# A change to a kernel

A Trainium2 kernel in raw Bass. Each change is traced through the code before it is run; then its result is given, and at the end why.

## The inputs

From the reference program:

~~~python
kernel_name = 'mk_adj_ffn_d1_adj_r2_e00a68'
~~~

The reference program's inputs, by name, type and shape:

~~~text
x: float32 [10000, 128]
adj: float32 [10000, 10000]
L0_gnn_item_feat: float32 [10000, 128]
L0_gnn_W_item: float32 [128, 128]
L0_gnn_b_item: float32 [128]
L0_gnn_W_user: float32 [128, 128]
L0_gnn_b_user: float32 [128]
L0_ffn_gate_w: float32 [128, 8]
L0_ffn_gate_b: float32 [8]
L0_ffn_w1: float32 [8, 128, 512]
L0_ffn_b1: float32 [8, 512]
L0_ffn_w2: float32 [8, 512, 128]
L0_ffn_b2: float32 [8, 128]
~~~

## The kernel

This version passes the check below. Parts that the changes do not touch are left out, as marked.

~~~python
import concourse.bass as bass
from concourse import mybir
from contextlib import ExitStack
P = 128
T = 10000
N = 10000
D = 128
E = 8
F = 512
FC = F // P
C = 1563
EPS = 1e-5
U = 500
NB = T // U
TP = 125
TJ = U // TP
KT = N // P
REST = N - KT * P
CT = 2
# ... lines 20 to 34 stand in the diff
STORE_LAG = 3
PROB, TOKEN, XN, W = 128, 129, 130, 258
NATS = 4
NOWHERE = 1 << 20
# ... lines 39 to 45 stand in the diff
    ALU, ACT, AX = mybir.AluOpType, mybir.ActivationFunctionType, mybir.AxisListType.X
    slots = nc.dram_tensor("slots", (EMPTY + TAIL, W), f32, kind="Internal").ap()
    x_v = x.rearrange("(u p j) d -> u p j d", p=TP, j=TJ)
    out_v = out.rearrange("(u p j) d -> u p j d", p=TP, j=TJ)
    y_all = nc.dram_tensor("y_all", (E, P, CP), f32, kind="Internal").ap()
    def rows_at(first, n):
        rows = slots[bass.ds(first, n * ROWS), :] if type(first) is not int else slots[first:first + n * ROWS, :]
        return rows.rearrange("(k p) w -> p k w", p=ROWS)
    def wait_alone(engine, semaphore, value):
        if type(value) is not int:
            engine.compute_val(value)
        engine.wait_ge(consts_in, 32)
        engine.wait_ge(semaphore, value)
    def stream(ctx, cst, wgt):
        def sb(name, shape, dt=f32):
            return ctx.enter_context(nc.sbuf_tensor(name, shape, dt))
        def pb(name, shape):
            return ctx.enter_context(nc.psum_tensor(name, shape, f32))
        def sem(name):
            return ctx.enter_context(nc.semaphore(name))
        h_hi = sb("h_hi", [P, (KT + 1) * D], f32r)
        h_lo = sb("h_lo", [P, (KT + 1) * D], f32r)
        raw = [sb(f"raw{i}", [P, CT * U]) for i in range(RAW)]
# ... lines 69 to 71 left out
        early = sb("early", [P, max(4 * CT * P, max(GROUPS) * W)])
        itm = [early[:, i * CT * P:(i + 1) * CT * P] for i in range(4)]
        fill = early[0:ROWS, 0:max(GROUPS) * W].rearrange("p (k w) -> p k w", w=W)
        b_part = [sb(f"b_part{i}", [PARTS, D], bf16) for i in range(PARTS)]
        b_left = [sb(f"b_left{i}", [PARTS, D]) for i in range(PARTS - 1)]
        b_sum = [sb(f"b_sum{i}", [PARTS, D]) for i in range(PARTS - 1)]
# ... lines 78 to 85 stand in the diff
        mv2 = sb("mv2", [TP, TJ, 2])
        std1 = sb("std1", [TP, TJ])
        std2 = sb("std2", [TP, TJ])
        rstd1 = sb("rstd1", [TP, TJ])
        rstd2 = sb("rstd2", [TP, TJ])
        xn1 = sb("xn1", [TP, TJ, D])
# ... lines 92 to 100 left out
        prob = sb("prob", [TP, TJ, E])
        cand = sb("cand", [TP, TJ, E])
        cmax = sb("cmax", [TP, TJ])
        onehot = sb("onehot", [TP, TJ, E])
        rowsum = sb("rowsum", [TP, E])
        carry = sb("carry", [TP, E])
        before = sb("before", [TP, TJ, E])
        over = sb("over", [TP, TJ, E])
        where = sb("where", [TP, TJ, E])
        slot = sb("slot", [TP, TJ])
        slot_i = sb("slot_i", [TP, TJ], i32)
        tok = sb("tok", [TP, TJ])
        most = sb("most", [TP, 1])
        most_i = sb("most_i", [TP, 1], i32)
        tail_i = sb("tail_i", [1, E], i32)
        unused = sb("unused", [1, E, BLOCKS])
        acc = [pb(f"acc{i}", [P, U]) for i in range(2)]
        ps_r = pb("ps_r", [TP, TJ, D])
        ps_x1 = pb("ps_x1", [P, U])
        ps_x2 = pb("ps_x2", [P, U])
        ps_l = pb("ps_l", [TP, 64])
        ps_h = [pb(f"ps_h{i}", [P, CT * D]) for i in range(2)]
        zeroed, empty_set, fill_set = sem("zeroed"), sem("empty_set"), sem("fill_set")
        carried, tail_ready = sem("carried"), sem("tail_ready")
        raw_full = [sem(f"raw_full{i}") for i in range(RAW)]
        rest_full = sem("rest_full")
        itm_full = [sem(f"itm_full{i}") for i in range(4)]
        x_full = [sem(f"x_full{i}") for i in range(2)]
        hi_ready, lo_ready, chunk_done, user_added = sem("hi_ready"), sem("lo_ready"), sem("chunk_done"), sem("user_added")
# ... lines 130 to 152 stand in the diff
            return raw[c % RAW][:] if c < FULL else raw_rest[:]
        block = ctx.enter_context(nc.Block())
        @block.sync
        def _(sp):
            sp.dma_start(cst[:], const).then_inc(consts_in, 16)
            sp.dma_start(wgt[:], weights).then_inc(consts_in, 16)
# ... lines 159 to 162 left out
            def body(u, par):
                first = type(u) is int and u == 0
                if not (type(u) is int and u < 2):
                    sp.wait_ge(x1_ready, u - 1)
                sp.dma_start(xin[par][:], x_v[u]).then_inc(x_full[par], 16)
                for c in range(FULL):
                    if first:
                        load_item(c)
                    if not (first and c < RAW):
                        sp.wait_ge(lo_ready, u * CHUNKS + (c - RAW + 1))
                    row, at = c * CT // PER_ROW, c * CT % PER_ROW
                    sp.dma_start(raw[c % RAW][:], adj_main[u, row, :, at * U:(at + CT) * U]).then_inc(raw_full[c % RAW], 16)
                    if c == 10:
                        if first:
                            sp.wait_ge(zeroed, 1)
                        else:
                            sp.wait_ge(lo_ready, u * CHUNKS)
                        sp.dma_start(raw_rest[0:REST, :], adj_rest[u, :, :]).then_inc(rest_full, 16)
                    if c == 6 and not (type(u) is int and u < 2):
                        store_x1(u - 2)
                    if type(u) is int and u == 1 and c == 12:
                        sp.wait_ge(fill_set, 2)
                        sp.dma_start(rows_at(EMPTY, max(GROUPS)), fill).then_inc(empty_set, 16)
            def store_x1(v):
                wait_alone(sp, most_ready, v + 1)
# ... lines 188 to 196 stand in the diff
                    sp.wait_ge(consts_in, 32)
                    tail = sp.value_load(tail_i[0:1, e:e + 1], min_val=0, max_val=EMPTY - TAIL)
                    sp.dma_start(rows_at(tail, max(GROUPS)), fill).then_inc(tails_set, 16)
            blocks(sp, body)
            sp.dma_start(w1r_0[:], w1[0]).then_inc(w_first, 16)
            sp.dma_start(w2r_0[:], w2[0].rearrange("(f p) d -> p f d", p=P)).then_inc(w_first, 16)
            store_x1(NB - 2)
# ... lines 204 to 210 stand in the diff
            def h_high(c):
                act.wait_ge(h_made, c + 1)
                rows, n, at = (P, CT * D, c * CT * D) if c < FULL else (REST, D, KT * D)
                nc.scalar.activation(h_hi[0:rows, at:at + n], ps_h[c % 2][0:rows, 0:n], ACT.Copy).then_inc(hhi_ready, 1)
            def split_high(u, c):
                if c < FULL:
                    loads = (FULL - c % RAW - 1) // RAW + 1
                    act.wait_ge(raw_full[c % RAW], (u * loads + (c // RAW + 1)) * 16)
                else:
                    act.wait_ge(rest_full, (u + 1) * 16)
                if not (type(u) is int and u == 0 and c < SPLIT):
                    act.wait_ge(chunk_done, u * CHUNKS + (c - SPLIT + 1))
                nc.scalar.activation(a_hi[c % SPLIT][:, 0:tiles(c) * U], source(c), ACT.Copy).then_inc(hi_ready, 1)
            def relu(v, par):
                act.wait_ge(chunk_done, (v + 1) * CHUNKS)
                if not (type(v) is int and v == 0):
                    act.wait_ge(relu_turned, v)
                nc.scalar.activation(rt[:], acc[par][:], ACT.Relu, bias=wgt[:, BUSER:BUSER + 1]).then_inc(relu_ready, 1)
# ... lines 229 to 231 left out
            def std_2(v):
                act.wait_ge(mv2_ready, v + 1)
                nc.scalar.activation(std2[:], mv2[:, :, 1], ACT.Sqrt, bias=eps[0:TP, :]).then_inc(std2_ready, 1)
            def copy_xn1t(u):
                act.wait_ge(xn1_turned, u + 1)
                if not (type(u) is int and u == 0):
                    act.wait_ge(user_added, u)
                nc.scalar.activation(xn1t[:], ps_x1[:], ACT.Copy).then_inc(xn1t_ready, 1)
            def copy_xn2t(v):
                act.wait_ge(xn2_turned, v + 1)
                if not (type(v) is int and v == 0):
                    act.wait_ge(logits_made, v)
                nc.scalar.activation(xn2t[:], ps_x2[:], ACT.Copy).then_inc(xn2t_ready, 1)
# ... lines 245 to 247 left out
            def body(u, par):
                first = type(u) is int and u == 0
                for c in range(CHUNKS):
                    split_high(u, c)
                    if first and c + 1 < CHUNKS:
                        h_high(c + 1)
                    if c == 3 and not first:
                        relu(u - 1, 1 - par)
                    if c == 13:
                        std_1(u)
                        if not first:
                            std_2(u - 1)
                    if c == 23:
                        copy_xn1t(u)
                    if c == 20 and not first:
                        copy_xn2t(u - 1)
                    if c == 26 and not first:
                        exp_(u - 1)
            act.wait_ge(consts_in, 32)
            act.wait_ge(set_up, 1)
            h_high(0)
            blocks(act, body)
            relu(NB - 1, 1)
            std_2(NB - 1)
            copy_xn2t(NB - 1)
            exp_(NB - 1)
        @block.vector
        def _(dve):
            def bias_parts():
                nc.vector.memset(ones_b[:], 1.0)
                left = wgt[0:PARTS, BITEM:BITEM + D]
                for i in range(PARTS):
                    nc.vector.tensor_copy(b_part[i][:], left).then_inc(b_step, 1)
                    dve.wait_ge(b_step, 2 * i + 1)
                    own = cst[0:PARTS, IDENT + i:IDENT + i + 1]
# ... lines 283 to 287 left out
                    elif i + 1 < PARTS:
                        nc.vector.scalar_tensor_tensor(out=b_sum[i][:], in0=b_part[i][:], scalar=own, in1=b_sum[i - 1][:],
                                                       op0=ALU.mult, op1=ALU.add).then_inc(b_step, 1)
                    if i + 1 < PARTS:
                        dve.wait_ge(b_step, 2 * i + 2)
                own = cst[0:PARTS, IDENT + PARTS - 1:IDENT + PARTS]
                for k in range(CT):
                    last = nc.vector.scalar_tensor_tensor(out=b_rows[:, k, :], in0=b_part[PARTS - 1][:], scalar=own,
                                                          in1=b_sum[PARTS - 2][:], op0=ALU.mult, op1=ALU.add)
                last.then_inc(b_ready, 1)
            nc.vector.memset(raw_rest[:], 0.0).then_inc(zeroed, 1)
            nc.vector.memset(eps[:], EPS)
            nc.vector.memset(carry[:], 0.0)
            nc.vector.memset(h_hi[:, KT * D:].bitcast(f32), 0.0)
            nc.vector.memset(h_lo[:, KT * D:].bitcast(f32), 0.0).then_inc(set_up, 1)
            dve.wait_ge(consts_in, 32)
            nc.vector.tensor_copy(tok[:], cst[0:TP, TOK0:TOK0 + TJ])
# ... lines 305 to 316 left out
            def stats_1(u, par):
                dve.wait_ge(x_full[par], (u + (2 - par)) * 8)
                for j in range(TJ):
                    last = nc.vector.bn_stats(st1[:, j, :], xin[par][:, j, :])
                last.then_inc(st1_ready, 1)
                wait_alone(dve, st1_ready, u + 1)
                for j in range(TJ):
                    last = nc.vector.bn_aggr(mv1[:, j, :], st1[:, j, :])
                last.then_inc(mv1_ready, 1)
            def norm_1(u, par):
                dve.wait_ge(std1_ready, u + 1)
                nc.vector.reciprocal(rstd1[:], std1[:]).then_inc(rstd1_ready, 1)
                dve.wait_ge(rstd1_ready, u + 1)
                if not (type(u) is int and u == 0):
                    dve.wait_ge(xn1_turned, u)
                for j in range(TJ):
                    last = nc.vector.tensor_scalar(xn1[:, j, :], xin[par][:, j, :], mv1[:, j, 0:1], rstd1[:, j:j + 1],
                                                   ALU.subtract, ALU.mult)
# ... lines 335 to 348 stand in the diff
                    last = nc.vector.bn_aggr(mv2[:, j, :], st2[:, j, :])
                last.then_inc(mv2_ready, 1)
            def norm_2(v):
                dve.wait_ge(std2_ready, v + 1)
                nc.vector.reciprocal(rstd2[:], std2[:]).then_inc(rstd2_ready, 1)
                dve.wait_ge(rstd2_ready, v + 1)
# ... lines 355 to 361 stand in the diff
                return a.unsqueeze(2).to_broadcast([TP, TJ, E])
            steps = [0]
            def step(v, instruction):
                steps[0] += 1
                instruction.then_inc(route, 1)
                dve.wait_ge(route, v * ROUTE_STEPS + steps[0])
            def gate_shift(v):
                steps[0] = 0
                dve.wait_ge(logits_made, v + 1)
                gateb = wgt[0:TP, GATEB:GATEB + TJ * E].rearrange("p (j e) -> p j e", e=E)
                step(v, nc.vector.tensor_tensor(logit[:], ps_l[:, 0:TJ * E].rearrange("p (j e) -> p j e", e=E), gateb, ALU.add))
                step(v, nc.vector.reduce_max(lmax[:], logit[:], AX))
                nc.vector.tensor_tensor(logit[:], logit[:], wide(lmax[:]), ALU.subtract).then_inc(shifted_ready, 1)
            def softmax(v):
                dve.wait_ge(exp_ready, v + 1)
# ... lines 377 to 385 stand in the diff
                step(v, nc.vector.tensor_tensor(onehot[:], cand[:], wide(cmax[:]), ALU.is_equal))
                nc.vector.reduce_sum(rowsum[:], onehot[:].rearrange("p j e -> p e j"), AX).then_inc(rowsum_ready, 1)
            def place(v):
                dve.wait_ge(counts_made, v + 1)
                step(v, nc.vector.tensor_tensor(before[:, 0, :], ps_l[:, 32:32 + E], carry[:], ALU.add))
                for j in range(1, TJ):
                    step(v, nc.vector.tensor_tensor(before[:, j, :], before[:, j - 1, :], onehot[:, j - 1, :], ALU.add))
            def address(v):
                last = nc.vector.tensor_tensor(carry[:], carry[:], ps_l[:, 40:40 + E], ALU.add)
                if type(v) is int and v == NB - 1:
                    last.then_inc(carried, 1)
                    dve.wait_ge(carried, 1)
                    nc.vector.scalar_tensor_tensor(out=tail_i[:], in0=carry[0:1, :], scalar=float(C), in1=cst[0:1, EOFF:EOFF + E],
                                                   op0=ALU.min, op1=ALU.add).then_inc(tail_ready, 1)
                nc.vector.tensor_scalar(over[:], before[:], float(C), float(NOWHERE), ALU.is_ge, ALU.mult)
# ... lines 401 to 407 stand in the diff
                nc.vector.reduce_max(most[:], carry[:], AX)
                nc.vector.reduce_sum(slot[:], where[:], AX).then_inc(summed, 1)
                dve.wait_ge(summed, v + 1)
                nc.vector.tensor_copy(slot_i[:], slot[:]).then_inc(slots_ready, 1)
                nc.vector.tensor_copy(most_i[:], most[:]).then_inc(most_ready, 1)
                assert steps[0] == ROUTE_STEPS, steps[0]
            def page_table():
                def table(o):
                    return cst[0:1, o:o + E * BLOCKS].rearrange("p (e b) -> p e b", e=E)
                nc.vector.tensor_tensor(unused[:], table(PSTART), carry[0:1, :].unsqueeze(2).to_broadcast([1, E, BLOCKS]),
                                        ALU.is_ge).then_inc(carried, 1)
                dve.wait_ge(carried, 2)
                nc.vector.scalar_tensor_tensor(out=page_i[:], in0=unused[:], scalar=float(EMPTY), in1=table(PBASE),
                                               op0=ALU.mult, op1=ALU.max).then_inc(pages_ready, 1)
            def body(u, par):
                first = type(u) is int and u == 0
                for c in range(CHUNKS):
                    split_low(u, c)
                    if first and c + 1 < CHUNKS:
                        h_low(c + 1)
                    if c == 2:
                        stats_1(u, par)
                    if c == 17:
                        norm_1(u, par)
                    if not first:
                        if c == 8:
                            add_x1(u - 1, 1 - par)
                        if c == 10:
# ... lines 436 to 442 stand in the diff
                        if c == 28:
# ... lines 444 to 454 stand in the diff
            add_x1(NB - 1, 1)
            stats_2(NB - 1)
            norm_2(NB - 1)
            gate_shift(NB - 1)
            softmax(NB - 1)
            choose(NB - 1)
            count_rows(NB - 1)
            place(NB - 1)
            address(NB - 1)
            slots_of(NB - 1)
            page_table()
        @block.tensor
        def _(pe):
            def make_h(c):
# ... lines 469 to 477 left out
                for k in range(n):
                    items = itm[c % 4][:, k * P:(k + 1) * P] if c < FULL else wgt[:, ITREST:ITREST + REST]
                    last = nc.tensor.matmul(ps_h[c % 2][0:rows, k * D:(k + 1) * D], items, wgt[:, WIT:WIT + D],
                                            start=False, stop=(k == n - 1))
                last.then_inc(h_made, 1)
            def products(u, par, c):
                if type(u) is int and u == 0:
                    pe.wait_ge(hlo_ready, c + 1)
                pe.wait_ge(lo_ready, u * CHUNKS + (c + 1))
                if c == 0 and not (type(u) is int and u < 2):
                    pe.wait_ge(relu_ready, u - 1)
                for k in range(tiles(c)):
# ... lines 490 to 492 left out
                    nc.tensor.matmul(acc[par][:], wh, hi, start=(t == 0), stop=False)
                    nc.tensor.matmul(acc[par][:], wh, lo, start=False, stop=False)
                    last = nc.tensor.matmul(acc[par][:], wl, hi, start=False, stop=(t == KT))
                last.then_inc(chunk_done, 1)
            def user_part(u, par):
                pe.wait_ge(xn1t_ready, u + 1)
                nc.tensor.matmul(acc[par][:], wgt[:, WUT:WUT + D], xn1t[:], start=False, stop=False).then_inc(user_added, 1)
            def turn_xn1(u):
                pe.wait_ge(xn1_ready, u + 1)
                for j in range(TJ):
                    last = nc.tensor.transpose(ps_x1[:, j * TP:(j + 1) * TP], xn1[:, j, :], ident[0:TP, 0:TP])
                last.then_inc(xn1_turned, 1)
            def turn_relu(v):
                pe.wait_ge(relu_ready, v + 1)
                for j in range(TJ):
                    last = nc.tensor.transpose(ps_r[:, j, :], rt[:, j * TP:(j + 1) * TP], ident)
                last.then_inc(relu_turned, 1)
# ... lines 510 to 516 stand in the diff
                for j in range(TJ):
                    last = nc.tensor.matmul(ps_l[:, j * E:(j + 1) * E], xn2t[:, j * TP:(j + 1) * TP], wgt[:, GATEW:GATEW + E],
                                            start=True, stop=True)
                last.then_inc(logits_made, 1)
            def count(v):
                pe.wait_ge(rowsum_ready, v + 1)
                nc.tensor.matmul(ps_l[:, 32:32 + E], cst[0:TP, TRI:TRI + TP], rowsum[:], start=True, stop=True)
                nc.tensor.matmul(ps_l[:, 40:40 + E], cst[0:TP, ONES:ONES + TP], rowsum[:], start=True, stop=True).then_inc(counts_made, 1)
            def body(u, par):
                first = type(u) is int and u == 0
                for c in range(CHUNKS):
                    if first and c + AHEAD < CHUNKS:
                        make_h(c + AHEAD)
                    products(u, par, c)
                    if c == 19:
                        turn_xn1(u)
                    if c == 26:
                        user_part(u, par)
                    if not first:
                        if c == 5:
                            turn_relu(u - 1)
                        if c == 17:
                            turn_xn2(u - 1)
                        if c == 21:
                            logits(u - 1)
                        if c == 30:
                            count(u - 1)
            pe.wait_ge(consts_in, 32)
            make_h(0)
            make_h(1)
            blocks(pe, body)
            turn_relu(NB - 1)
            turn_xn2(NB - 1)
            logits(NB - 1)
            count(NB - 1)
        @block.gpsimd
        def _(pool):
            def scatter(v):
# ... lines 555 to 569 stand in the diff
        def pb(name, shape):
            return ctx.enter_context(nc.psum_tensor(name, shape, f32))
        def sem(name):
            return ctx.enter_context(nc.semaphore(name))
        GC = max(GROUPS) * ROWS
        w1r = [w1r_0, sb("w1r1", [P, F])]
# ... lines 576 to 580 left out
        nat = [sb(f"nat{i}", [ROWS, BLOCKS, W]) for i in range(NATS)]
# ... lines 582 to 584 left out
        hh = [sb(f"hh{i}", [P, FC, n * ROWS], f32r) for i, n in enumerate(GROUPS)]
        hl = [sb(f"hl{i}", [P, FC, n * ROWS], f32r) for i, n in enumerate(GROUPS)]
# ... lines 587 to 594 left out
        ps_o = [pb(f"ps_o{i}", [ROWS, 4, D]) for i in range(2)]
        w_full = [sem(f"w_full{i}") for i in range(2)]
        nat_full = [sem(f"nat_full{i}") for i in range(NATS)]
        nat_first = sem("nat_first")
        whi_ready, wlo_ready, x_turned = sem("whi_ready"), sem("wlo_ready"), sem("x_turned")
        xh_ready, xl_ready, up_made, relu_done = sem("xh_ready"), sem("xl_ready"), sem("up_made"), sem("relu_done")
        hh_ready, hl_ready, down_made, yt_ready = sem("hh_ready"), sem("hl_ready"), sem("down_made"), sem("yt_ready")
        y_turned, res_ready = sem("y_turned"), sem("res_ready")
        y_stored = [sem(f"y_stored{i}") for i in range(2)]
        flagging, bad_counted = sem("flagging"), sem("bad_counted")
        written = [sem(f"written{i}") for i in range(NATS)]
        ident = cst[:, IDENT:IDENT + P]
        def each(e, body):
            for n in range(E):
                body(n, n % 2)
        def at(n, least):
            return not (type(n) is int and n < least)
        def of(e, par):
# ... lines 613 to 615 left out
        def cols(g):
            return GFIRST[g] * ROWS, GROUPS[g] * ROWS
        def ahead(e, q, g, lead, do):
            if g + lead < G:
                do(e, q, g + lead)
            elif not (type(e) is int and e == E - 1):
                do(e + 1, 1 - q, g + lead - G)
        def behind(e, q, g, lag, do):
            if g >= lag:
                do(e, q, g - lag)
            elif not (type(e) is int and e == 0):
                do(e - 1, 1 - q, g - lag + G)
        def finish(e, q, g, do):
            if type(e) is int and e == E - 1 and g > 0:
# ... lines 630 to 636 left out
        block = ctx.enter_context(nc.Block())
        @block.sync
        def _(sp):
# ... lines 640 to 644 left out
            def load_x(e):
                for g in range(G):
                    first = e == 0 and g == 0
                    if at(e, NATS):
                        sp.wait_ge(written[e % NATS], (e // NATS) * (16 * BLOCKS))
                    sp.wait_ge(pages_ready, 1)
                    page = sp.value_load(page_i[0:1, e, GFIRST[g]:GFIRST[g] + 1], min_val=0, max_val=EMPTY)
                    sp.dma_start(nat[e % NATS][:, GFIRST[g]:GFIRST[g] + GROUPS[g], :],
                                 rows_at(page, GROUPS[g])).then_inc(nat_first if first else nat_full[e % NATS], 16)
# ... lines 654 to 657 left out
            def body(e, q):
                if not (type(e) is int and e == E - 1):
                    load_x(e + 1)
                    load_w(e + 1, 1 - q)
                for g in range(G):
                    behind(e, q, g, STORE_LAG, store_y)
# ... lines 664 to 671 left out
        def _(act):
# ... lines 673 to 710 left out
            def body(e, q):
                for g in range(G):
                    relu(e, q, g)
                    ahead(e, q, g, LEAD, x_high)
                    behind(e, q, g, DOWN_LAG, y_out)
                    if g == 1 and not (type(e) is int and e == E - 1):
                        w_high(e + 1, 1 - q)
# ... lines 718 to 724 left out
        def _(dve):
# ... lines 726 to 744 left out
            def result(e, q, g):
# ... lines 746 to 751 left out
                for k in range(GROUPS[g]):
                    row = nat[e % NATS][:, GFIRST[g] + k, :]
                    last = nc.vector.scalar_tensor_tensor(out=row[:, 0:D], in0=ps_o[b][:, k, :], scalar=row[:, PROB:PROB + 1],
                                                          in1=row[:, 0:D], op0=ALU.mult, op1=ALU.add)
                last.then_inc(res_ready, 1)
            def body(e, q):
                others = not (type(e) is int and e == E - 1)
                for g in range(G):
                    ahead(e, q, g, LEAD, x_low)
                    if g == 2 and others:
                        w_low(e + 1, 1 - q)
                    soon = type(e) is int and e == E - 1 and g > 1
                    if soon:
                        finish(e, q, g, result)
                    split_h(e, g)
                    if not soon:
                        finish(e, q, g, result)
# ... lines 769 to 771 left out
            each(dve, body)
# ... lines 773 to 779 left out
            nc.vector.reduce_sum(ybads[:], ybad[:], AX).then_inc(flagging, 1)
# ... lines 781 to 783 left out
        def _(pe):
            def turn_x(e, q, g):
# ... lines 786 to 790 left out
                for k in range(GROUPS[g]):
                    last = nc.tensor.transpose(ps_x[:, k * ROWS:(k + 1) * ROWS], nat[e % NATS][:, GFIRST[g] + k, XN:W],
                                               ident[0:ROWS, 0:ROWS])
                last.then_inc(x_turned, 1)
            def up(e, q, g):
# ... lines 796 to 799 left out
                for f in range(FC):
                    if not (type(e) is int and e == 0 and g == 0):
# ... lines 802 to 807 left out
            def down(e, q, g):
                _, n = cols(g)
                pe.wait_ge(hl_ready, e * G + (g + 1))
                if not (type(e) is int and e == 0 and g == 0):
                    pe.wait_ge(yt_ready, e * G + g)
                for f in range(FC):
# ... lines 814 to 817 left out
                    last = nc.tensor.matmul(o, w2l[q][:, f, :], hi, start=False, stop=(f == FC - 1))
                last.then_inc(down_made, 1)
            def turn_y(e, q, g):
                b = g % 2
                pe.wait_ge(yt_ready, e * G + (g + 1))
                if not (type(e) is int and e == 0 and g < 2):
                    pe.wait_ge(res_ready, e * G + (g - 1))
                for k in range(GROUPS[g]):
                    last = nc.tensor.transpose(ps_o[b][:, k, :], yt[b][:, k * ROWS:(k + 1) * ROWS], ident)
                last.then_inc(y_turned, 1)
            def body(e, q):
                for g in range(G):
                    up(e, q, g)
                    ahead(e, q, g, LEAD, turn_x)
                    behind(e, q, g, DOWN_LAG, down)
                    finish(e, q, g, turn_y)
            for g in range(LEAD):
                turn_x(0, 0, g)
            each(pe, body)
# ... lines 837 to 840 left out
            nc.tensor.matmul(ps_x[0:1, 0:1], ybads[:], cst[:, ONES:ONES + 1], start=True, stop=True).then_inc(bad_counted, 1)
        @block.gpsimd
        def _(pool):
            def write(e, q, g):
                wait_alone(pool, res_ready, e * G + (g + 1))
                for k in range(GROUPS[g]):
                    row = nat[e % NATS][:, GFIRST[g] + k, :]
                    token = row.bitcast(i32)[:, TOKEN:TOKEN + 1]
                    nc.gpsimd.indirect_dma_start(out, bass.IndirectOffsetOnAxis(ap=token, axis=0), row[:, 0:D], None,
                                                 bounds_check=T - 1, oob_is_err=False).then_inc(written[e % NATS], 16)
# ... lines 851 to 856 stand in the diff
            for i in range(NATS):
                pool.wait_ge(written[i], len(range(i, E, NATS)) * (16 * BLOCKS))
    def guard(ctx, cst):
        def sb(name, shape, dt=f32):
            return ctx.enter_context(nc.sbuf_tensor(name, shape, dt))
        yb = sb("yb", [P, ROWS])
        row = sb("row", [ROWS, W])
        y = sb("y", [ROWS, D])
        above = sb("above", [ROWS, D])
        below = sb("below", [ROWS, D])
        less = sb("less", [ROWS, D])
        finite = sb("finite", [ROWS, D], i32)
        fixed = sb("fixed", [ROWS, D])
        ps = ctx.enter_context(nc.psum_tensor("ps", [ROWS, D], f32))
        loaded, turned, guarding, rewritten, block_free = [
            ctx.enter_context(nc.semaphore(n)) for n in ("loaded", "turned", "guarding", "rewritten", "block_free")]
        STEPS = 5
        def every(engine, body):
            flag = engine.value_load(not_finite[0:1, 0:1])
            with engine.If(flag > 0):
                with engine.Fori(0, E) as e:
                    with engine.Fori(0, BLOCKS) as b:
                        body(e, b, e * BLOCKS + (b + 1))
        block = ctx.enter_context(nc.Block())
        @block.sync
        def _(sp):
            def body(e, b, k):
                sp.wait_ge(block_free, k)
                sp.dma_start(yb[:], y_all[e, :, bass.ds(b * ROWS, ROWS)]).then_inc(loaded, 16)
                page = sp.value_load(page_i[0:1, e, bass.ds(b, 1)], min_val=0, max_val=EMPTY)
                sp.dma_start(row[:], slots[bass.ds(page, ROWS), :]).then_inc(loaded, 16)
            every(sp, body)
        @block.tensor
        def _(pe):
            def body(e, b, k):
                pe.wait_ge(loaded, k * 32)
                nc.tensor.transpose(ps[:], yb[:], cst[:, IDENT:IDENT + P]).then_inc(turned, 1)
            every(pe, body)
        @block.vector
        def _(dve):
            def body(e, b, k):
                def step(i, instruction):
                    instruction.then_inc(guarding, 1)
                    wait_alone(dve, guarding, k * STEPS + (i - STEPS))
                wait_alone(dve, turned, k)
                step(1, nc.vector.tensor_scalar(y[:], ps[:], row[:, PROB:PROB + 1], None, ALU.mult))
                nc.vector.tensor_scalar(above[:], y[:], 0.0, 1e4, ALU.is_gt, ALU.mult)
                nc.vector.tensor_scalar(below[:], y[:], 0.0, 1e4, ALU.is_lt, ALU.mult)
                step(2, nc.vector.tensor_tensor(less[:], y[:], y[:], ALU.subtract))
                nc.vector.tensor_scalar(finite[:], less[:], 0.0, None, ALU.is_equal)
                step(3, nc.vector.tensor_tensor(fixed[:], above[:], below[:], ALU.subtract))
                step(4, nc.vector.copy_predicated(fixed[:], finite[:], y[:]))
                step(5, nc.vector.tensor_tensor(fixed[:], fixed[:], row[:, 0:D], ALU.add))
            every(dve, body)
        @block.gpsimd
        def _(pool):
            pool.sem_inc(block_free, 1)
            def body(e, b, k):
                wait_alone(pool, guarding, k * STEPS)
                nc.gpsimd.indirect_dma_start(out, bass.IndirectOffsetOnAxis(ap=row[:].bitcast(i32)[:, TOKEN:TOKEN + 1], axis=0),
                                             fixed[:], None, bounds_check=T - 1, oob_is_err=False).then_inc(rewritten, 16)
                wait_alone(pool, rewritten, k * 16)
                pool.sem_inc(block_free, 1)
            every(pool, body)
    with ExitStack() as ctx:
        not_finite = ctx.enter_context(nc.sbuf_tensor("not_finite", [1, 1], i32))
        consts_in = ctx.enter_context(nc.semaphore("consts_in"))
# ... lines 924 to 929 stand in the diff
        cst = ctx.enter_context(nc.sbuf_tensor("cst", [P, CONST_W], f32))
        wgt = ctx.enter_context(nc.sbuf_tensor("wgt", [P, WEIGHT_W], f32))
        with ExitStack() as inner:
            stream(inner, cst, wgt)
        with ExitStack() as inner:
            experts(inner, cst, wgt)
        with ExitStack() as inner:
            guard(inner, cst)
def kernel(x, adj, L0_gnn_item_feat, L0_gnn_W_item, L0_gnn_b_item, L0_gnn_W_user, L0_gnn_b_user,
# ... lines 939 to 943 left out
    a = np.asarray(adj).reshape(NB, TP, TJ, N)
    main = np.empty((NB, KT // PER_ROW, P, PER_ROW, TJ, TP), f)
    for u in range(NB):
        t = np.ascontiguousarray(a[u].transpose(2, 1, 0))
        main[u] = t[:KT * P].reshape(KT // PER_ROW, PER_ROW, P, TJ, TP).transpose(0, 2, 1, 3, 4)
    rest = np.ascontiguousarray(a[:, :, :, KT * P:].transpose(0, 3, 2, 1)).reshape(NB, REST, U)
    item_t = np.ascontiguousarray(np.asarray(L0_gnn_item_feat).T)
    const = np.zeros((P, CONST_W), f)
    const[:, IDENT:IDENT + P] = np.eye(P)
    const[:, TRI:TRI + P] = np.triu(np.ones((P, P)), 1)
    const[:, ONES:ONES + P] = 1.0
    const[:, REV:REV + TJ * E] = np.tile(np.arange(E, 0, -1), TJ)
    const[:, EOFF:EOFF + TJ * E] = np.tile(np.arange(E) * REGION, TJ)
    const[:, TOK0:TOK0 + TJ] = np.arange(P)[:, None] * TJ + np.arange(TJ)
    const[0, PBASE:PBASE + E * BLOCKS] = (np.arange(E)[:, None] * REGION + np.arange(BLOCKS) * ROWS).ravel()
    const[0, PSTART:PSTART + E * BLOCKS] = np.tile(np.repeat(np.array(GFIRST) * ROWS, GROUPS), E)
# ... lines 960 to 969 left out
    arrays = {
        "adj_main": main.reshape(NB, KT // PER_ROW, P, PER_ROW * U), "adj_rest": rest, "x_in": np.ascontiguousarray(x),
# ... lines 972 to 979 left out
~~~

## The check

Each version is built for the chip and then run in the instruction-level simulator with its race detector on. The run must end, and the outputs must be finite and agree with the reference within bounds. A version can fail by a data race, a semaphore race, a deadlock, NaN or inf, wrong values, a read of memory that it has not written, or a refusal by the build. The simulator fills memory that was never written with NaN and refuses most reads of bytes that still belong to an earlier tile.

## Change 1, to the kernel above

~~~diff
--- before.py
+++ after.py
@@ -20,15 +20,15 @@
 FULL = KT // CT
 CHUNKS = FULL + 1
 PER_ROW = 26
-RAW = 10
+RAW = 8
 SPLIT = 5
 PARTS = 3
 AHEAD = 2
-ROWS = 112
-BLOCKS = 14
+ROWS = 122
+BLOCKS = 13
 CP = ROWS * BLOCKS
-GROUPS = [4, 4, 3, 3]
-GFIRST = [0, 4, 8, 11]
+GROUPS = [4, 3, 3, 3]
+GFIRST = [0, 4, 7, 10]
 G = len(GROUPS)
 LEAD = 2
 DOWN_LAG = 2
@@ -39,7 +39,7 @@
 TAIL = max(GROUPS) * ROWS
 REGION = CP + TAIL
 EMPTY = E * REGION
-IDENT, TRI, ONES, REV, EOFF, TOK0, PBASE, PSTART, CONST_W = 0, 128, 256, 384, 416, 448, 452, 564, 676
+IDENT, TRI, ONES, REV, EOFF, TOK0, PBASE, PSTART, CONST_W = 0, 128, 256, 384, 416, 448, 452, 556, 660
 WIT, WUT, BITEM, ITREST, GATEW, GATEB, BUSER, B1, B2, WEIGHT_W = 0, 128, 256, 384, 400, 408, 440, 441, 473, 481
 def build(nc, adj_main, adj_rest, x, item_t, const, weights, w1, w2, out):
     f32, f32r, bf16, i32 = mybir.dt.float32, mybir.dt.float32r, mybir.dt.bfloat16, mybir.dt.int32
@@ -78,8 +78,6 @@
         b_rows = sb("b_rows", [PARTS, CT, D], bf16)
         ones_b = sb("ones_b", [PARTS, P], bf16)
         xin = [sb(f"xin{i}", [TP, TJ, D]) for i in range(2)]
-        pay = sb("pay", [TP, TJ, W])
-        pay_i = pay[:].bitcast(i32)
         st1 = sb("st1", [TP, TJ, 6])
         st2 = sb("st2", [TP, TJ, 6])
         mv1 = sb("mv1", [TP, TJ, 2])
@@ -130,23 +128,20 @@
         h_made, hhi_ready, hlo_ready = sem("h_made"), sem("hhi_ready"), sem("hlo_ready")
         st1_ready, mv1_ready, std1_ready, rstd1_ready = sem("st1_ready"), sem("mv1_ready"), sem("std1_ready"), sem("rstd1_ready")
         xn1_ready, xn1_turned, xn1t_ready = sem("xn1_ready"), sem("xn1_turned"), sem("xn1t_ready")
-        relu_ready, relu_turned, x1_ready, x1_stored = sem("relu_ready"), sem("relu_turned"), sem("x1_ready"), sem("x1_stored")
+        relu_ready, relu_turned, x1_ready = sem("relu_ready"), sem("relu_turned"), sem("x1_ready")
         st2_ready, mv2_ready, std2_ready, rstd2_ready = sem("st2_ready"), sem("mv2_ready"), sem("std2_ready"), sem("rstd2_ready")
         xn2_ready, xn2_turned, xn2t_ready, logits_made = sem("xn2_ready"), sem("xn2_turned"), sem("xn2t_ready"), sem("logits_made")
         route = sem("route")
         shifted_ready, exp_ready, rowsum_ready, counts_made = sem("shifted_ready"), sem("exp_ready"), sem("rowsum_ready"), sem("counts_made")
-        slots_ready, scattered = sem("slots_ready"), sem("scattered")
+        slots_ready, scattered = sem("slots_ready"), [sem(f"scattered{i}") for i in range(2)]
         most_ready = sem("most_ready")
         placed, summed, set_up = sem("placed"), sem("summed"), sem("set_up")
         b_step, b_ready = sem("b_step"), sem("b_ready")
         ROUTE_STEPS = 16
         ident = cst[:, IDENT:IDENT + P]
         def blocks(e, body):
-            body(0, 0)
-            body(1, 1)
-            with e.Fori(1, NB // 2) as i:
-                body(i * 2, 0)
-                body(i * 2 + 1, 1)
+            for u in range(NB):
+                body(u, u % 2)
         def tiles(c):
             return CT if c < FULL else 1
         def source(c):
@@ -188,9 +183,9 @@
                 sp.wait_ge(consts_in, 32)
                 most = sp.value_load(most_i[0:1, 0:1])
                 with sp.If(most > C):
-                    sp.dma_start(out_v[v], pay[:, :, 0:D]).then_inc(x1_stored, 16)
+                    sp.dma_start(out_v[v], pay[v % 2][:, :, 0:D]).then_inc(x1_stored[v % 2], 16)
                 with sp.Else():
-                    sp.sem_inc(x1_stored, 16)
+                    sp.sem_inc(x1_stored[v % 2], 16)
             def fill_tails():
                 wait_alone(sp, tail_ready, 1)
                 for e in range(E):
@@ -204,7 +199,6 @@
             fill_tails()
             store_x1(NB - 1)
             sp.wait_ge(empty_set, 16)
-            sp.wait_ge(x1_stored, 16 * NB)
             sp.wait_ge(w_first, 32)
         @block.scalar
         def _(act):
@@ -335,14 +329,14 @@
                 last.then_inc(xn1_ready, 1)
             def add_x1(v, par):
                 dve.wait_ge(relu_turned, v + 1)
-                if not (type(v) is int and v == 0):
-                    dve.wait_ge(scattered, v * (16 * TJ))
-                    dve.wait_ge(x1_stored, v * 16)
-                nc.vector.tensor_tensor(pay[:, :, 0:D], ps_r[:], xin[par][:], ALU.add).then_inc(x1_ready, 1)
+                if v >= 2:
+                    dve.wait_ge(scattered[par], v // 2 * (16 * TJ))
+                    dve.wait_ge(x1_stored[par], v // 2 * 16)
+                nc.vector.tensor_tensor(pay[par][:, :, 0:D], ps_r[:], xin[par][:], ALU.add).then_inc(x1_ready, 1)
             def stats_2(v):
                 dve.wait_ge(x1_ready, v + 1)
                 for j in range(TJ):
-                    last = nc.vector.bn_stats(st2[:, j, :], pay[:, j, 0:D])
+                    last = nc.vector.bn_stats(st2[:, j, :], pay[v % 2][:, j, 0:D])
                 last.then_inc(st2_ready, 1)
                 wait_alone(dve, st2_ready, v + 1)
                 for j in range(TJ):
@@ -355,7 +349,7 @@
                 if not (type(v) is int and v == 0):
                     dve.wait_ge(xn2_turned, v)
                 for j in range(TJ):
-                    last = nc.vector.tensor_scalar(pay[:, j, XN:W], pay[:, j, 0:D], mv2[:, j, 0:1], rstd2[:, j:j + 1],
+                    last = nc.vector.tensor_scalar(pay[v % 2][:, j, XN:W], pay[v % 2][:, j, 0:D], mv2[:, j, 0:1], rstd2[:, j:j + 1],
                                                    ALU.subtract, ALU.mult)
                 last.then_inc(xn2_ready, 1)
             def wide(a):
@@ -377,9 +371,9 @@
                 step(v, nc.vector.reduce_sum(esum[:], ex[:], AX))
                 step(v, nc.vector.reciprocal(rsum[:], esum[:]))
                 step(v, nc.vector.tensor_tensor(prob[:], ex[:], wide(rsum[:]), ALU.mult))
-                step(v, nc.vector.reduce_max(pay[:, :, PROB], prob[:], AX))
+                step(v, nc.vector.reduce_max(pay[v % 2][:, :, PROB], prob[:], AX))
             def choose(v):
-                step(v, nc.vector.tensor_tensor(cand[:], prob[:], wide(pay[:, :, PROB]), ALU.is_equal))
+                step(v, nc.vector.tensor_tensor(cand[:], prob[:], wide(pay[v % 2][:, :, PROB]), ALU.is_equal))
                 step(v, nc.vector.tensor_tensor(cand[:], cand[:], cst[0:TP, REV:REV + TJ * E].rearrange("p (j e) -> p j e", e=E), ALU.mult))
                 step(v, nc.vector.reduce_max(cmax[:], cand[:], AX))
             def count_rows(v):
@@ -401,7 +395,7 @@
                 step(v, nc.vector.tensor_tensor(where[:], before[:], cst[0:TP, EOFF:EOFF + TJ * E].rearrange("p (j e) -> p j e", e=E), ALU.add))
                 step(v, nc.vector.tensor_tensor(where[:], where[:], over[:], ALU.add))
             def slots_of(v):
-                nc.vector.tensor_copy(pay_i[:, :, TOKEN], tok[:])
+                nc.vector.tensor_copy(pay[v % 2][:].bitcast(i32)[:, :, TOKEN], tok[:])
                 nc.vector.tensor_scalar(tok[:], tok[:], float(U), None, ALU.add)
                 nc.vector.tensor_tensor(where[:], where[:], onehot[:], ALU.mult).then_inc(placed, 1)
                 dve.wait_ge(placed, v + 1)
@@ -436,7 +430,7 @@
                             stats_2(u - 1)
                         if c == 15:
                             norm_2(u - 1)
-                        if c == 24:
+                        if c == 25:
                             gate_shift(u - 1)
                         if c == 27:
                             softmax(u - 1)
@@ -444,11 +438,11 @@
                             choose(u - 1)
                         if c == 29:
                             count_rows(u - 1)
-                        if c == 32:
+                        if c == 35:
                             place(u - 1)
-                        if c == 33:
+                        if c == 36:
                             address(u - 1)
-                        if c == 34:
+                        if c == 37:
                             slots_of(u - 1)
             h_low(0)
             blocks(dve, body)
@@ -510,7 +504,7 @@
             def turn_xn2(v):
                 pe.wait_ge(xn2_ready, v + 1)
                 for j in range(TJ):
-                    last = nc.tensor.transpose(ps_x2[:, j * TP:(j + 1) * TP], pay[:, j, XN:W], ident[0:TP, 0:TP])
+                    last = nc.tensor.transpose(ps_x2[:, j * TP:(j + 1) * TP], pay[v % 2][:, j, XN:W], ident[0:TP, 0:TP])
                 last.then_inc(xn2_turned, 1)
             def logits(v):
                 pe.wait_ge(xn2t_ready, v + 1)
@@ -555,15 +549,16 @@
                 wait_alone(pool, slots_ready, v + 1)
                 for j in range(TJ):
                     nc.gpsimd.indirect_dma_start(slots, bass.IndirectOffsetOnAxis(ap=slot_i[:, j:j + 1], axis=0),
-                                                 pay[:, j, :], None, bounds_check=EMPTY - 1,
-                                                 oob_is_err=False).then_inc(scattered, 16)
+                                                 pay[v % 2][:, j, :], None, bounds_check=EMPTY - 1,
+                                                 oob_is_err=False).then_inc(scattered[v % 2], 16)
             pool.wait_ge(h_made, CHUNKS)
             nc.gpsimd.memset(fill, 0.0).then_inc(fill_set, 1)
             pool.wait_ge(fill_set, 1)
             nc.gpsimd.memset(fill[:, :, TOKEN].bitcast(i32), NOWHERE).then_inc(fill_set, 1)
-            with pool.Fori(0, NB) as v:
+            for v in range(NB):
                 scatter(v)
-            pool.wait_ge(scattered, 16 * TJ * NB)
+            for i in range(2):
+                pool.wait_ge(scattered[i], 16 * TJ * NB // 2)
     def experts(ctx, cst, wgt):
         def sb(name, shape, dt=f32):
             return ctx.enter_context(nc.sbuf_tensor(name, shape, dt))
@@ -851,6 +846,8 @@
             def body(e, q):
                 for g in range(G):
                     finish(e, q, g, write)
+            for i in range(2):
+                pool.wait_ge(x1_stored[i], 16 * NB // 2)
             each(pool, body)
             for g in range(G - DOWN_LAG, G):
                 write(E - 1, 1, g)
@@ -924,6 +921,8 @@
         w1r_0 = ctx.enter_context(nc.sbuf_tensor("w1r0", [P, F], f32))
         w2r_0 = ctx.enter_context(nc.sbuf_tensor("w2r0", [P, FC, D], f32))
         w_first = ctx.enter_context(nc.semaphore("w_first"))
+        pay = [ctx.enter_context(nc.sbuf_tensor(f"pay{i}", [TP, TJ, W], f32)) for i in range(2)]
+        x1_stored = [ctx.enter_context(nc.semaphore(f"x1_stored{i}")) for i in range(2)]
         page_i = ctx.enter_context(nc.sbuf_tensor("page_i", [1, E, BLOCKS], i32))
         pages_ready = ctx.enter_context(nc.semaphore("pages_ready"))
         tails_set = ctx.enter_context(nc.semaphore("tails_set"))
~~~

### Trace

1. The hunks in order.
- Constants: RAW 10→8, ROWS 112→122, BLOCKS 14→13, GROUPS and GFIRST new. The table offsets PSTART and CONST_W move.
- Buffers: the single `pay` leaves `stream`. Two `pay{i}` and two `x1_stored{i}` appear in the outer stack, and `scattered` becomes a pair.
- `blocks` is unrolled in Python for all u.
- `store_x1` uses the parity buffer and semaphore. The final SP wait on x1_stored goes, and GpSimd waits in `experts` replace it.
- `add_x1` waits only for v>=2, per parity. stats_2, norm_2, softmax, choose, slots_of, turn_xn2 and scatter index `pay[v % 2]`.
- The DVE schedule moves: gate_shift to 25, place 35, address 36, slots_of 37.
- The Pool scatter loop is unrolled, with two final waits.

2. Constants. GROUPS sums to 13 and GFIRST is 0,4,7,10. CP = 122*13 = 1586, at least C = 1563. TAIL = 488, REGION = 2074, EMPTY = 16592. PBASE 452 + 8*13 = 556 = PSTART, and 556+104 = 660 = CONST_W. The largest tail is 7*2074+1563 = 16081, under the bound EMPTY-TAIL = 16104. A group that starts below the count reads at most 488 rows beyond the count, and `fill_tails` writes 488 from there. These agree.

3. Shapes. A group of 4 gives 488 fp32 columns, 1952 bytes, inside a 2 KiB bank. `ps_o` is [122,4,128], exactly 2048 bytes. `ident[0:ROWS, 0:ROWS]` follows ROWS. `early` is max(1024, 1032) columns, so `fill` fits.

4. Space. `stream` loses two raw buffers of 4000 bytes and gains one pay of 4*258*4 = 4128, so it shrinks. `experts` now also holds both pays, 8256 bytes, against a nat saving of 4*258*4*4 = 16512 bytes. The h tiles grow a little in total. Other tiles are left out, and the total cannot be formed. No pressure is visible.

5. Raw ring with RAW=8. FULL = 39 and CHUNKS = 40. For u=1, c=0 the wait is lo_ready >= 33; slot 0's last user was chunk 32 of block 0, the 33rd increment. At c=6 the wait is 39, and slot 6 last held chunk 38, the 39th. At c=7 it waits for 40, while slot 7 last held 31, which is stricter than needed. Chunk 39 uses raw_rest, issued at c=10 of the earlier block, so no cycle arises. On ACT, `loads` for residue 0 is (38-0)//8+1 = 5 (0,8,16,24,32) and for residue 7 is 31//8+1 = 4. Both match.

6. Schedule shifts. ACT's exp_ at c=26 needs shifted_ready from DVE c=25, and DVE softmax at 27 needs exp_ready. DVE reaches 25 with high halves that ACT issues before its exp. PE count at 30 needs rowsum from DVE 29, and place at 35 waits counts_made. SP at c=6 of block u waits most_ready u-1, made at DVE c=37 of block u-1, whose raw chunks are already issued. There is no deadlock. ROUTE_STEPS stays at 16 because no step was added.

7. Reuse of pay. add_x1(2) waits scattered[0] >= 64 and x1_stored[0] >= 16, which are exactly block 0's four scatters and its store. add_x1(19) waits scattered[1] >= 9*64 = 576 and x1_stored[1] >= 144, covering blocks 1 to 17. The PE read by turn_xn2(v-2) is behind logits and the later route steps. `pay` itself is ordered. TOKEN, PROB and XN are all written under the same index before scatter.

8. End counts. scattered[i] >= 16*4*20//2 = 640 is 10 blocks of 64. x1_stored[i] >= 160 is 10 of 16, waited before Pool's writes to `out`. The store DMAs may run into `experts`, but pay and the semaphores live in the outer stack. These close.

9. The old waits in add_x1 covered more than `pay`. What else does scatter(v) read? Its offsets are `slot_i[:, j:j + 1]`, and `slot_i = sb("slot_i", [TP, TJ], i32)` is still one buffer. Its writer is `nc.vector.tensor_copy(slot_i[:], slot[:]).then_inc(slots_ready, 1)`. In the earlier version add_x1(v) waited scattered >= v*64, all scatters through v-1, before slots_of(v) rewrote slot_i.
Now take v=1. `if v >= 2` is false, so add_x1(1) waits on no scatter. slots_of(1) waits placed >= 2, then summed >= 2, both raised by DVE, and writes slot_i. Pool's scatter(0) started after slots_ready >= 1 and is reading slot_i through four indirect DMAs. Nothing makes DVE wait for scattered[0] >= 64 by then.

10. Is there an indirect path? Pool signals only `scattered` and, once, `fill_set`. SP waits fill_set but not the scatters, and ACT and PE wait on neither. The only DVE wait on Pool's scatters printed is in add_x1. A middle trip, v=10: add_x1(10) waits scattered[0] >= 320, which covers blocks 0,2,4,6,8, while scatter(9) counts on scattered[1] and is unwaited. slots_of(10) overwrites slot_i with scatter(9) possibly outstanding. About a block of streaming separates them in time, but distance in time is no order. The page "DMA: Bandwidth & Descriptors" of the Trainium skill gives the completion semaphore as the ordering available to a kernel author.

11. The same test for `most_i`, also single. slots_of(v) writes it, and SP's `value_load(most_i...)` in store_x1(v-1) reads it. In the middle, store_x1(v-1) sits at c=6 of body v+1, and SP issues later raw loads that DVE must see through ACT before c=37, so that is ordered. At the end, store_x1(18) follows the loop, while DVE's slots_of(19) runs in its tail. add_x1(19) waits x1_stored[1] only, and block 18 counts on x1_stored[0]. Nothing orders SP's load before DVE's `tensor_copy(most_i[:], most[:])`, so this is a second unordered pair. It could even hand block 18 the counts of block 19.

12. Remaining places. Unrolled value_loads repeat in `load_x` as well. `tok` is touched by DVE alone. Part of DVE's code (lines 305 to 316) is left out, but slots_of's lines up to the slot_i write are all printed and hold no wait on scattered.

13. Weighing. Constants, ring, schedule and pay parity hold up. The halved waits leave slot_i exposed from v=1 on every pair of blocks, and most_i at the last one. The first met is slot_i: DVE's write against Pool's indirect read with no semaphore between them. The forecast is a data race; the main doubt is whether the detector judges by actual overlap in time, where the long gap would hide it.

Verdict before the run: it fails with a data race (chance of passing: 21 in 100).

### Result

The version failed with a data race.

~~~text
RaceCondition: Single-core race (core 0)
WRITE(slot_i) without proper synchronization with prior op READ(slot_i) that updates scattered0 to 16, but this WRITE only waited on scattered0 >= 0.
Prior Instruction I-14694 :  PL DMACopy out=[dt.float32@slots_set:[[258, 17080], [1, 258]]] in=[dt.float32@pay0_set:[[1032, 125], [1, 258]], dt.int32@slot_i_set:[[4, 125], [1, 1]], R[Pool_val_16591_14692]] queue=qPoolDynamic mode=Copy oob_is_err=False cce_op=AluOpType.bypass single_packet=False ant_dge_precooked=False  update:S[scattered0]+=16
Current Instruction I-5414 : DVE TensorCopy wait:S[summed]>=2 out=[dt.int32@slot_i_set:[[4, 125], [1, 4]]] in=[dt.float32@slot_set:[[4, 125], [1, 4]]]  update:S[slots_ready]++1
~~~

## Why change 1 failed

Another version passed the same check. Against the failing version (the hunks that bear on the fault; 3 others are left out):

~~~diff
--- before.py
+++ after.py
@@ -106,10 +106,8 @@
         over = sb("over", [TP, TJ, E])
         where = sb("where", [TP, TJ, E])
         slot = sb("slot", [TP, TJ])
-        slot_i = sb("slot_i", [TP, TJ], i32)
+        slot_i = [sb(f"slot_i{i}", [TP, TJ], i32) for i in range(2)]
         tok = sb("tok", [TP, TJ])
-        most = sb("most", [TP, 1])
-        most_i = sb("most_i", [TP, 1], i32)
         tail_i = sb("tail_i", [1, E], i32)
         unused = sb("unused", [1, E, BLOCKS])
         acc = [pb(f"acc{i}", [P, U]) for i in range(2)]
@@ -399,11 +390,9 @@
                 nc.vector.tensor_scalar(tok[:], tok[:], float(U), None, ALU.add)
                 nc.vector.tensor_tensor(where[:], where[:], onehot[:], ALU.mult).then_inc(placed, 1)
                 dve.wait_ge(placed, v + 1)
-                nc.vector.reduce_max(most[:], carry[:], AX)
                 nc.vector.reduce_sum(slot[:], where[:], AX).then_inc(summed, 1)
                 dve.wait_ge(summed, v + 1)
-                nc.vector.tensor_copy(slot_i[:], slot[:]).then_inc(slots_ready, 1)
-                nc.vector.tensor_copy(most_i[:], most[:]).then_inc(most_ready, 1)
+                nc.vector.tensor_copy(slot_i[v % 2][:], slot[:]).then_inc(slots_ready, 1)
                 assert steps[0] == ROUTE_STEPS, steps[0]
             def page_table():
                 def table(o):
@@ -548,7 +537,7 @@
             def scatter(v):
                 wait_alone(pool, slots_ready, v + 1)
                 for j in range(TJ):
-                    nc.gpsimd.indirect_dma_start(slots, bass.IndirectOffsetOnAxis(ap=slot_i[:, j:j + 1], axis=0),
+                    nc.gpsimd.indirect_dma_start(slots, bass.IndirectOffsetOnAxis(ap=slot_i[v % 2][:, j:j + 1], axis=0),
                                                  pay[v % 2][:, j, :], None, bounds_check=EMPTY - 1,
                                                  oob_is_err=False).then_inc(scattered[v % 2], 16)
             pool.wait_ge(h_made, CHUNKS)
~~~

`slots_of(v)` on DVE runs `nc.vector.tensor_copy(slot_i[:], slot[:])`, while the four indirect DMAs of `scatter(v-1)` take their offsets from that same single `slot_i`. In the passing kernel `add_x1(v)` protected it: `dve.wait_ge(scattered, v * (16 * TJ))` covered every earlier scatter before DVE reached `slots_of(v)`.

The change doubled `pay` and cut that wait to `if v >= 2:` with `scattered[par]`. At v=1 DVE has waited for nothing on scattered[0]. I-5414, with `summed>=2`, therefore overwrites slot_i while I-14694, a scatter out of pay0 that takes scattered0 to 16, has no ordered end. The message says so: "only waited on scattered0 >= 0".

In the repair `slot_i` becomes a pair, written and read as `slot_i[v % 2]`. The wait for v // 2 * 64 then covers the last reader of that copy, block v-2. This is a cure.

The deciding rule comes from the message: an engine's write over bytes that another engine's DMA reads must be ordered behind that DMA's completion, here by a wait covering the earlier read's semaphore. The DMA page of the Trainium skill agrees that a kernel author's ordering is the completion semaphore. On a chip a late scatter would take the next block's offsets and put rows in wrong slots. The two accesses lie about a block of streaming apart, so whether that happens is not settled (not run).

The trace in hindsight. The forecast was right. Step 9 decided it, with the very pair, v=1, and `summed >= 2` of the message.

Step 4 is false: "a nat saving of 4*258*4*4 = 16512 bytes". One block fewer in four buffers saves 4*258*4 = 4128 bytes. Step 10 is false: fill_set signalled "once". It gets two increments.

The result settles step 13's doubt: the detector goes by waits, not by overlap in time. Step 11's second fault, `most_i` at block 19, is real by the code but not run. The passing version deletes `most_i`. Step 4's total and step 12's remark touched left-out lines.

To carry over. When a buffer is doubled and its reuse wait is relaxed to every second trip, list every other single buffer that the old wait also protected, such as the offsets that an indirect DMA reads, and double or guard each one.
